# A change to a kernel

A Trainium2 kernel in Tile. Each change is traced through the code before it is run; then its result is given, and at the end why.

## The kernel

This version passes the check below. Parts that the changes do not touch are left out, as marked.

~~~python
from contextlib import ExitStack
import concourse.bass as bass
import concourse.tile as tile
from concourse import mybir
from concourse.bass import ds
from concourse._compat import with_exitstack
from concourse.masks import make_identity
F32 = mybir.dt.float32
F32R = mybir.dt.float32r
F16 = mybir.dt.float16
BF16 = mybir.dt.bfloat16
I32 = mybir.dt.int32
U32 = mybir.dt.uint32
AF = mybir.ActivationFunctionType
ALU = mybir.AluOpType
AX = mybir.AxisListType
N = 625
T = 125
NT = N // T
NP = N + 1
# ... lines 21 to 31 stand in the diff
OVB = 6
ROWS = REG + OVB * 128
# ... lines 34 to 40 stand in the diff
MAGIC = 1.5 * 2.0 ** 23
@with_exitstack
def gps_layer(ctx: ExitStack, tc: tile.TileContext, x, src, dst,
              ws0, wn0, b0, ws1, wn1, b1, wq, wk, wv, wo, bo,
              router_w, w1, w2, sgu, sdown, sgw, out):
    nc = tc.nc
    const = ctx.enter_context(tc.tile_pool(name="const", bufs=1))
    big = ctx.enter_context(tc.tile_pool(name="big", bufs=6))
    wts = ctx.enter_context(tc.tile_pool(name="wts", bufs=3))
    tmp = ctx.enter_context(tc.tile_pool(name="tmp", bufs=5))
    small = ctx.enter_context(tc.tile_pool(name="small", bufs=4))
    psum = ctx.enter_context(tc.tile_pool(name="psum", bufs=8, space=bass.MemoryType.PSUM))
    dram = ctx.enter_context(tc.tile_pool(name="dram", bufs=1, space=bass.MemoryType.DRAM))
    def slot_t(name, dt=F32R):
        t = big.tile([128, KT, NP], dt, name=name, tag="big")
        return t
    def slot_n(name, dt=F32):
        t = big.tile([128, NT, D], dt, name=name, tag="big")
        return t
    def bank(name="ps"):
        return psum.tile([128, 512], F32, name=name, tag="ps")
    def split(srcap, hi, lo, eng=None):
        return (nc.scalar.copy(hi, srcap), (eng or nc.vector).tensor_sub(lo, srcap, hi.bitcast(F32)))
    class Stream:
        def __init__(self, ahead, pair=None):
            self.pair, self.one, self.ready = pair, None, []
# ... lines 67 to 69 left out
        def add(self, ap):
            self.todo.append(ap)
        def load(self, upto):
            while self.loaded < min(upto, len(self.todo), self.stop or upto):
# ... lines 74 to 76 left out
                if self.one is not None:
                    r = self.one
                elif self.more is not None and self.loaded % 2:
                    r = self.more.tile([128, D], F32, name="wmore", tag="wmore", bufs=MORE)
                else:
                    r = wts.tile([128, D], F32, name="wraw", tag="wraw")
# ... lines 83 to 88 left out
        def next(self, eng=None):
            if self.ready:
                return self.ready.pop(0)
            i = self.used
            self.used += 1
            self.load(max(i + self.ahead, i + 1))
            ap = self.todo[i]
            r = self.raw.pop(i)
            if self.pair is not None:
                hi, lo = self.pair[:, i % 2, 0, :], self.pair[:, i % 2, 1, :]
            else:
                hi = wts.tile([128, D], F32R, name="whi", tag="whi")
                lo = wts.tile([128, D], F32R, name="wlo", tag="wlo")
            split(r, hi, lo, eng)
            b = ap.shape[2]
            return (hi.rearrange("p (a b) -> p a b", b=b), lo.rearrange("p (a b) -> p a b", b=b))
# ... lines 105 to 107 left out
    def rows_ap(w, half, u):
        return w.rearrange("(k p) n -> p k n", p=128)[:, 2 * u:2 * u + 2, half * 512:(half + 1) * 512]
    def row_aps(w):
        return [rows_ap(w, half, u) for half in range(2) for u in range(4)]
# ... lines 112 to 114 left out
    def add_ws(w, base=0):
        for o in range(KT):
            st.add(cols_ap(w, base + o))
    def add_ts(w):
        for ap in row_aps(w):
            st.add(ap)
# ... lines 121 to 128 left out
    for o in range(KT):
        st.add(cols_ap(sgu, o))
        st.add(cols_ap(sgu, KT + o))
    def turned_aps(w):
        return [rows_ap(w, half, u) for half, u in TURNED]
    turns, turn_v = None, {}
    def ranked(w, aps, r, i):
        if r not in turn_v:
            turn_v[r] = nc.sync.value_load(turns[0:1, r:r + 1], min_val=0, max_val=NE - 1)
        return aps(w[ds(turn_v[r], 1)].rearrange("e k n -> (e k) n"))[i]
    for r in RANKS:
        for w, aps in ((w1, pair_aps), (w2, row_aps)) if r < WIDE else ((w1, row_aps), (w2, turned_aps)):
            for i in range(8):
                st.add(lambda w=w, aps=aps, r=r, i=i: ranked(w, aps, r, i))
    st.stop = len(st.todo)
    add_ts(sdown)
    def ts_half(xh, xl, accs, first=True, last=True, step=None):
        for u in range(4):
            wh, wl = st.next()
            for t in range(NT):
                c = slice(t * T, (t + 1) * T)
                for k in range(2):
                    kt = 2 * u + k
                    f = first and kt == 0
                    s = last and kt == KT - 1
                    nc.tensor.matmul(accs[t][:T, :], xh[:, kt, c], wh[:, k, :], start=f, stop=False)
                    nc.tensor.matmul(accs[t][:T, :], xh[:, kt, c], wl[:, k, :], start=False, stop=False)
                    nc.tensor.matmul(accs[t][:T, :], xl[:, kt, c], wh[:, k, :], start=False, stop=s)
            if step:
                step(u)
    def ws_tile(xh, xl, accs, parts, last=True, w=None, step=None):
        wh, wl = w or st.next()
        for kt in range(KT):
            for (c0, n), ps in zip(parts, accs):
                c = slice(c0, c0 + n)
                s = last and kt == KT - 1
                nc.tensor.matmul(ps[:, :n], wh[:, kt, :], xh[:, kt, c], start=kt == 0, stop=False)
                nc.tensor.matmul(ps[:, :n], wh[:, kt, :], xl[:, kt, c], start=False, stop=False)
# ... lines 167 to 172 stand in the diff
    nc.vector.memset(warm, 1.0)
# ... lines 174 to 181 stand in the diff
    psw = bank("pswarm")
    for i in range(WARM):
        nc.tensor.matmul(psw, cold[:, :128], cold, start=i == 0, stop=i == WARM - 1)
    mid = edgep.tile([128, 1], F32, name="mid")
    nc.gpsimd.memset(mid, MAGIC)
    def stats(xt, mv, half=None, order=None):
        st6 = half if half is not None else small.tile([128, 2, 6], F32, name="bnst")
        for h in range(2):
            if half is None:
                order(nc.vector.bn_stats(st6[:T, h, :], xt[:, h * 512:(h + 1) * 512]))
        nc.vector.bn_aggr(mv, st6[:T])
    def inv_std(var, y, z, a):
        nc.vector.tensor_scalar(a, var, EPS, None, op0=ALU.add)
# ... lines 195 to 198 left out
        nc.vector.tensor_scalar(z, z, -0.5, 1.5, op0=ALU.mult, op1=ALU.add)
        nc.vector.tensor_mul(y, y, z)
    def normalise(eng, yt, xt, mean, y, z):
        if eng is nc.vector:
            nc.vector.tensor_scalar(yt, xt, mean, y, op0=ALU.subtract, op1=ALU.mult)
        else:
            nc.vector.scalar_tensor_tensor(z, mean, -1.0, y, op0=ALU.mult, op1=ALU.mult)
            nc.scalar.activation(yt, xt, AF.Identity, bias=z, scale=y)
    def by_k(nat):
        return nat.rearrange("p (c k) -> p k c", k=KT)
    def to_t(nat, t, hi, lo, order=None):
        for g in range(2):
            ps = bank("pst").rearrange("p (a b) -> p a b", b=128)
            for k in range(4):
                kt = 4 * g + k
                tr = nc.tensor.transpose(ps[:, k, :T], nat[:, kt], ident[:T, :T])
                if order:
                    order(tr)
            done = split(ps[:, :, :T], hi[:, 4 * g:4 * g + 4, t * T:(t + 1) * T],
                         lo[:, 4 * g:4 * g + 4, t * T:(t + 1) * T])
        return done
    def pad(*tiles):
        for t in tiles:
            nc.vector.memset(t[:, :, N:NP].bitcast(F32), 0.0)
    def recip(dsttile, a, scratch):
        nc.vector.reciprocal(dsttile, a)
        nc.vector.scalar_tensor_tensor(scratch, dsttile, -1.0, a, op0=ALU.mult, op1=ALU.mult)
        nc.vector.tensor_scalar(scratch, scratch, 2.0, None, op0=ALU.add)
# ... lines 227 to 233 stand in the diff
        keep(nc.sync.dma_start(xts[:T, t, :], x[t * T:(t + 1) * T, :]))
# ... lines 235 to 241 stand in the diff
    lnv = const.tile([128, NT, 2], F32, name="lnv")
    lnt = const.tile([128, 3, NT], F32, name="lnt")
    def first_stats(t):
        stats(xts[:T, t, :], lnv[:T, t, :], order=keep)
    def first_norm(a, b):
        inv_std(lnv[:T, a:b, 1], lnt[:T, 0, a:b], lnt[:T, 1, a:b], lnt[:T, 2, a:b])
        y, z = lnt[:T, 0, :], lnt[:T, 1, :]
        nc.vector.scalar_tensor_tensor(z[:, a:b], lnv[:T, a:b, 0], -1.0, y[:, a:b], op0=ALU.mult, op1=ALU.mult)
        for t in range(a, b):
            xt = xts[:T, t, :]
            if t % 2:
                nc.scalar.activation(xt, xt, AF.Identity, bias=z[:, t:t + 1], scale=y[:, t:t + 1])
            else:
# ... lines 255 to 271 stand in the diff
        first_norm(0, 2)
        first_stats(2)
# ... lines 274 to 281 stand in the diff
    def keys_back(o):
        ke = kbuf[:, o % 3, :N]
        for t0, n in ((0, 3), (3, 2)):
            ps = bank("pskt").rearrange("p (a b) -> p a b", b=128)
            for t in range(n):
                nc.tensor.transpose(ps[:T, t, :], ke[:, (t0 + t) * T:(t0 + t + 1) * T], ident)
            nc.scalar.copy(knat[:T, t0:t0 + n, o * 128:(o + 1) * 128], ps[:T, :n, :])
    def keys_exp(o):
        ke = kbuf[:, o % 3, :N]
        mx = small.tile([128, 2], F32, name="mx")
        nc.vector.reduce_max(mx[:, 0:1], ke, axis=AX.X)
        nc.vector.tensor_scalar(mx[:, 1:2], mx[:, 0:1], -1.0, None, op0=ALU.mult)
        nc.scalar.activation(ke, ke, AF.Exp, bias=mx[:, 1:2], accum_out=ksum[:, o:o + 1])
    wks, kps = {}, [None]
    def keys_step(s):
# ... lines 297 to 299 left out
        if s in (0, 2, 4):
            wks[o] = st.next(nc.gpsimd)
        if (o, i, h) == (1, 1, 0):
            wks[3] = st.next(nc.gpsimd)
        if i == 0 and h == 0 and 2 < o < 2 * KT - 1:
            wks[o + 1] = st.next(nc.gpsimd if o < KT else None)
        if h == 0:
            kps[0] = bank("psk")
        wh, wl = wks[o]
        c0, n = ((0, 2 * T), (2 * T, NP - 2 * T))[i] if o < 3 else PARTS[i]
        c, ps = slice(c0, c0 + n), kps[0]
        for kt in range(4 * h, 4 * h + 4):
            nc.tensor.matmul(ps[:, :n], wh[:, kt, :], xnh[:, kt, c], start=kt == 0, stop=False)
            nc.tensor.matmul(ps[:, :n], wh[:, kt, :], xnl[:, kt, c], start=False, stop=False)
            nc.tensor.matmul(ps[:, :n], wl[:, kt, :], xnh[:, kt, c], start=False, stop=kt == KT - 1)
        if h == 1:
            n = min(n, N - c0)
            if o < KT:
                nc.scalar.copy(kbuf[:, o % 3, c0:c0 + n], ps[:, :n])
            else:
                nc.scalar.activation(hself[:, o - KT, c0:c0 + n], ps[:, :n], AF.Identity,
                                     bias=b0t[:, o - KT:o - KT + 1])
    ks = [0]
    def keys_steps(n):
        for _ in range(n):
            k = ks[0]
            ks[0] += 1
            if 8 <= k < 4 * KT + 8 and k % 4 == 0:
                keys_exp((k - 8) // 4)
            if 12 <= k < 4 * KT + 12 and k % 4 == 0:
                keys_back((k - 12) // 4)
            if k < 8 * KT:
                keys_step(k)
    with tc.high_priority():
        keys_steps(4)
        first_stats(3)
        first_stats(4)
        first_norm(2, NT)
        first_turn(2, keep)
# ... lines 339 to 423 stand in the diff
    psb = bank("psb")
# ... lines 425 to 466 stand in the diff
            nc.tensor.transpose(ps[:, t, :T], degs[:T, 2, t0 + t:t0 + t + 1].to_broadcast([T, 128]), ident[:T, :T])
        nc.scalar.copy(dinv[:, t0 * T:(t0 + n) * T].rearrange("p (a b) -> p a b", b=T), ps[:, :n, :T])
    xsd = dram.tile([ROWS, D], F32, name="xsd")
    ysd = dram.tile([ROWS, D], F32, name="ysd")
    zt = const.tile([128, 256], F32, name="zt")
    zrows = [(xsd, r) for r in range(0, ROWS, 256)] + [(ysd, r) for r in range(REG, ROWS, 256)]
    def fill():
        for i, (buf, r) in enumerate(zrows):
            if i:
                nc.gpsimd.memset(zt, 0.0)
            else:
                nc.gpsimd.tensor_scalar(zt, hself[:, 7, :256], 0.0, 0.0, op0=ALU.max, op1=ALU.min)
            nc.gpsimd.dma_start(buf[r:r + 256, :].rearrange("(p a) (c d) -> p (a c) d", p=128, d=256),
                                zt[:, None, :].to_broadcast([128, 8, 256]))
    fill()
    qt = slot_t("qt", F32)
    def queries_back(half, t, q):
        qf = q.rearrange("p h d -> p (h d)")
        pt = bank("psqt").rearrange("p (a b) -> p a b", b=128)
        for k in range(4):
            nc.tensor.transpose(pt[:, k, :T], qf[:T, k * 128:(k + 1) * 128], ident[:T, :T])
        nc.scalar.copy(qt[:, 4 * half:4 * half + 4, t * T:(t + 1) * T], pt[:, :, :T])
    def queries(half, accs):
        for t in range(NT):
            ps = accs[t][:T, :].rearrange("p (h d) -> p h d", d=64)
            q = tmp.tile([128, 8, 64], F32, name="q", tag="tmp")
            qm = small.tile([128, 3, 8], F32, name="qm")
            nc.vector.reduce_max(qm[:T, 0, :], ps, axis=AX.X)
            nc.vector.tensor_tensor(q[:T], ps, qm[:T, 0, :, None].to_broadcast([T, 8, 64]), op=ALU.subtract)
            nc.scalar.activation(q[:T], q[:T], AF.Exp)
            nc.vector.reduce_sum(qm[:T, 0, :], q[:T], axis=AX.X)
            recip(qm[:T, 1, :], qm[:T, 0, :], qm[:T, 2, :])
# ... lines 499 to 522 stand in the diff
    for half in range(2):
        accs = [bank("psv") for _ in range(NT)]
        ts_half(xnh, xnl, accs, step=lambda u: values_step(half, u))
        vnat = vnat or slot_n("vnat")
        for t in range(NT):
            (nc.scalar.copy if t % 2 else nc.vector.tensor_copy)(
# ... lines 529 to 535 stand in the diff
        for t in range(NT):
            c = slice(o * 128, (o + 1) * 128)
            nc.tensor.matmul(ps[:, :128], knat[:T, t, c], vnat[:T, t, c], start=t == 0, stop=t == NT - 1)
        for h in range(2):
            r = slice(h * 64, (h + 1) * 64)
            nc.vector.tensor_scalar(cbd[r, o, r], ps[r, r], krs[r, o:o + 1], None, op0=ALU.mult)
    aoh, aol = slot_t("aoh"), slot_t("aol")
    for o in range(KT):
        for c0, n in PARTS:
            n = min(n, N - c0)
            ps = bank("psa")
            nc.tensor.matmul(ps[:, :n], cbd[:, o, :], qt[:, o, c0:c0 + n], start=True, stop=True)
            split(ps[:, :n], aoh[:, o, c0:c0 + n], aol[:, o, c0:c0 + n])
    bsums = big.tile([128, 2, D], F32, name="bsums", tag="big")
    bsum = bsums[:, 0, :]
    nc.gpsimd.dma_start(bsum[:T], b1[None, :].to_broadcast([T, D]))
    nc.gpsimd.dma_start(bsums[:T, 1, :], bo[None, :].to_broadcast([T, D]))
    nc.gpsimd.tensor_add(bsum[:T], bsum[:T], bsums[:T, 1, :])
    accd = dram.tile([N, D], F32, name="accd")
    for half in range(2):
        hs = slice(half * 512, (half + 1) * 512)
        accs = [bank("pso") for _ in range(NT)]
        ts_half(aoh, aol, accs)
        for t in range(NT):
            xr = tmp.tile([128, 512], F32, name="xr", tag="tmp")
            nc.gpsimd.dma_start(xr[:T], x[t * T:(t + 1) * T, hs])
            nc.gpsimd.tensor_add(xr[:T], xr[:T], bsum[:T, hs])
            nc.vector.tensor_add(xr[:T], accs[t][:T, :], xr[:T])
            nc.gpsimd.dma_start(accd[t * T:(t + 1) * T, hs], xr[:T])
    def neighbours(xh, xl, gh, gl):
        for half in range(2):
            hs = slice(half * 512, (half + 1) * 512)
            accs = [bank("psg") for _ in range(NT)]
            ts_half(xh, xl, accs)
            for t in range(NT):
# ... lines 571 to 582 stand in the diff
        nc.vector.scalar_tensor_tensor(htl[:, o, :N], hr[:, :N], 0.0, hth[:, o, :N].bitcast(F32),
                                       op0=ALU.max, op1=ALU.subtract)
    hrs = None
    for group in ((0, 1, 2), (3, 4, 5), (6, 7)):
        accs = {o: [bank("psag") for _ in PARTS] for o in group}
        def part(o, s, g, a, start=False, stop=False):
            for (c0, n), ps in zip(PARTS, accs[o]):
                nc.tensor.matmul(ps[:, :n], g[:T, s, o * 128:(o + 1) * 128], a[:T, s, c0:c0 + n],
                                 start=start, stop=stop)
        for o in group:
            part(o, 0, g0h, ath, start=True)
# ... lines 594 to 604 stand in the diff
            for (c0, n), ps in zip(PARTS, accs[o]):
                c = slice(c0, min(c0 + n, N))
                nc.vector.tensor_mul(hr[:, c], ps[:, :min(n, N - c0)], dinv[:, c])
            nc.vector.tensor_add(hr[:, :N], hr[:, :N], hself[:, o, :N])
            nc.scalar.activation(hth[:, o, :N], hr[:, :N], AF.Relu)
# ... lines 610 to 613 left out
    g1h, g1l = slot_n("g1h", F32R), slot_n("g1l", F32R)
    neighbours(hth, htl, g1h, g1l)
    x2 = slot_n("x2")
    for half in range(2):
        hs = slice(half * 512, (half + 1) * 512)
        accs = [bank("psx") for _ in range(NT)]
        ts_half(hth, htl, accs)
# ... lines 621 to 626 stand in the diff
            to_t(by_k(xfn[:T, t, :]), t, xfh, xfl, tc.keep_in_program_order)
    def last_mean(group, before=(), after={}):
        accs = {t: [bank("psm") for _ in range(2)] for t in group}
        def mean(t, s, a, g, start=False, stop=False):
            for h in range(2):
                nc.tensor.matmul(accs[t][h][:T, :], a[:T, s, t * T:(t + 1) * T], g[:T, s, h * 512:(h + 1) * 512],
                                 start=start, stop=stop)
        for t in group:
            mean(t, 0, ath, g1h, start=True)
# ... lines 636 to 647 stand in the diff
                xh = x2[:T, t, h * 512:(h + 1) * 512]
                nc.vector.scalar_tensor_tensor(xh, accs[t][h][:T, :], degs[:T, 2, t:t + 1], xh,
                                               op0=ALU.mult, op1=ALU.add)
                nc.vector.bn_stats(xst[:T, t, h, :], xh)
            last_norm(t)
            turn(after.get(t, ()))
    xfh, xfl, xfn = slot_t("xfh"), slot_t("xfl"), slot_n("xfn")
    pad(xfh, xfl)
    def last_norm(t):
        stats(None, lnv[:T, t, :], xst[:, t])
        y, z, a = (lnt[:T, i, t:t + 1] for i in range(3))
        inv_std(lnv[:T, t, 1:2], y, z, a)
        normalise(nc.scalar if t < NT - 1 else nc.vector, by_k(xfn[:T, t, :]),
# ... lines 661 to 666 stand in the diff
    nc.gpsimd.memset(rwf, 0.0)
    nc.gpsimd.dma_start(rwf[:, :, 0:NE], router_w.rearrange("(k p) e -> p k e", p=128))
    nc.gpsimd.dma_start(rwf[:, :, NE:NE + 1], sgw.rearrange("(k p) e -> p k e", p=128))
    rwp = late.tile([128, KT, 2, 10], F32R, name="rwp")
    rwz = late.tile([128, KT, 2, 10], F32R, name="rwz")
    split(rwf, rwp[:, :, 0, :], rwp[:, :, 1, :])
    nc.gpsimd.memset(rwz.bitcast(F32), 0.0)
    nc.gpsimd.tensor_copy(rwz[:, :, 0, :], rwp[:, :, 0, :].bitcast(F32))
    lgt = late.tile([20, NP], F32, name="lgt")
    def logits():
        for c0, n in PARTS:
            ps = bank("psr")
            c = slice(c0, c0 + n)
# ... lines 680 to 683 left out
    SPARTS = ((0, 3 * T - 1), (3 * T - 1, NP - 3 * T + 1))
    def shared_mul(o, g, u):
        for i, (c0, n) in enumerate(SPARTS):
            n = min(n, N - c0)
            sx = tmp.tile([128, 3 * T], F32, name="sgt", tag="tmp")
            nc.scalar.activation(sx[:, :n], g[i][:, :n], AF.Silu)
            nc.vector.tensor_mul(sx[:, :n], sx[:, :n], u[i][:, :n])
            split(sx[:, :n], sth[:, o, c0:c0 + n], stl[:, o, c0:c0 + n])
    wg, wu = st.next(), st.next()
    ga, up = [bank("psga")], [bank("psup")]
    ws_tile(xfh, xfl, ga, SPARTS[:1], w=wg)
    turn((3,))
    ws_tile(xfh, xfl, up, SPARTS[:1], w=wu)
    to_t(by_k(xfn[:T, 4, :]), 4, xfh, xfl)
    ga.append(bank("psga"))
    up.append(bank("psup"))
# ... lines 700 to 705 left out
    nc.gpsimd.iota(it8, pattern=[[1, NE]], base=0, channel_multiplier=0,
                   allow_small_or_imprecise_dtypes=True)
    onesb = late.tile([128, 128], BF16, name="onesb")
    nc.vector.memset(onesb, 1.0)
    before = late.tile([128, 128], BF16, name="before")
    jp = late.tile([128, 128], F32, name="jp")
    nc.gpsimd.iota(jp, pattern=[[1, 128]], base=0, channel_multiplier=-1,
                   allow_small_or_imprecise_dtypes=True)
    nc.vector.tensor_scalar(before, jp, 0.0, None, op0=ALU.is_gt)
    def rt(name, *shape, dt=F32):
        return late.tile([128, *shape], dt, name=name)
    bc = lambda ap, n: ap[:, :, None].to_broadcast([T, NT, n])
    b8 = lambda ap: ap[:, None, :].to_broadcast([T, NT, NE])
# ... lines 719 to 723 left out
    def expert_load(row, blocks):
        xb = late.tile([128, 2, D], F32, name="xb")
        if blocks == 1:
            after_scatters(nc.gpsimd.dma_start(xb[:, 0, :], xsd[ds(row, 128), :]))
        else:
            for q in range(4):
                after_scatters(nc.gpsimd.dma_start(
                    xb[q * 32:(q + 1) * 32].rearrange("r b f -> r (b f)").rearrange("r (t f) -> r t f", f=256),
                    xsd[ds(row, 256), q * 256:(q + 1) * 256].rearrange("(t r) f -> r t f", r=32)))
        return xb
    def expert_in(xb, blocks):
        xs = big.tile([128, 2, KT, 128 * blocks], F32R, name="xs", tag="big")
        if blocks == 1:
            for g in range(2):
                ps = bank("psxt").rearrange("p (a b) -> p a b", b=128)
                for k in range(4):
                    nc.tensor.transpose(ps[:, k, :], by_k(xb[:, 0, :])[:, 4 * g + k], ident)
                split(ps, xs[:, 0, 4 * g:4 * g + 4, :], xs[:, 1, 4 * g:4 * g + 4, :])
        else:
            for b in range(2):
                rows = xb[:, b, :].rearrange("p (t c k) -> p t k c", k=KT, c=32)
                for g in range(2):
                    k = slice(4 * g, 4 * g + 4)
                    raw = tmp.tile([128, 4, 128], F32, name="raw", tag="tmp")
                    tc.keep_in_program_order(nc.vector.transpose(
                        raw.rearrange("p k (t r) -> p t k r", r=32), rows[:, :, k]))
                    split(raw, xs[:, 0, k, b * 128:(b + 1) * 128], xs[:, 1, k, b * 128:(b + 1) * 128], nc.gpsimd)
# ... lines 751 to 755 left out
    r8 = lambda ap, n=T: ap[:, None, :].to_broadcast([n, NE, NE])
    c8 = lambda ap, n=T: ap[:, :, None].to_broadcast([n, NE, NE])
    turns = rt("turns", NE, dt=I32)
    for o in range(1, KT):
        if o == 2:
            lg, lgl = rt("lg", NT, 10), rt("lgl", NT, 10)
            pst = bank("pslt").rearrange("p (t e) -> p t e", e=32)
            for t in range(NT):
                nc.tensor.transpose(pst[:T, t, :20], lgt[:20, t * T:(t + 1) * T], ident[:20, :20])
            nc.scalar.copy(lgl[:T], pst[:T, :NT, 10:20])
# ... lines 766 to 768 left out
            nc.vector.reduce_max(pm[:T], lg[:T, :, :NE], axis=AX.X)
            nc.vector.tensor_tensor(prob[:T], lg[:T, :, :NE], bc(pm[:T], NE), op=ALU.subtract)
            nc.scalar.activation(prob[:T], prob[:T], AF.Exp)
            nc.vector.reduce_sum(pm[:T], prob[:T], axis=AX.X)
            recip(pq[:T], pm[:T], pscr[:T])
            nc.vector.tensor_tensor(prob[:T], prob[:T], bc(pq[:T], NE), op=ALU.mult)
# ... lines 775 to 786 left out
            hot = rt("hot", NT, NE, dt=BF16)
            nc.vector.tensor_add(hot[:T], oh[0][:T], oh[1][:T])
        if o == 3:
# ... lines 790 to 805 left out
            base, cap = rt("base", NE), rt("cap", NE)
# ... lines 807 to 878 left out
        for half in range(2):
# ... lines 880 to 887 left out
        for b, acc in enumerate(accs):
# ... lines 889 to 897 left out
    def expert_narrow(row, xs, nxt, between=None):
        he = big.tile([128, 2, KT, 128], F32R, name="he", tag="big")
        s = [None, None]
        def turn(g):
# ... lines 902 to 905 left out
        for half in range(2):
            acc = bank("pse")
# ... lines 908 to 912 left out
            s[half] = tmp.tile([128, 512], F32, name="set", tag="tmp")
            nc.scalar.activation(s[half], acc, AF.Silu)
        r = between() if between else None
        accs = [bank("psy") for _ in range(2)]
        for i, (half, u) in enumerate(TURNED):
# ... lines 918 to 921 left out
        for half in range(2):
# ... lines 923 to 938 left out
    with tc.If(n_over > 0):
        with tc.For_i(0, n_over, 1) as j:
            ej = nc.values_load(oi[0:1, ds(j, 1)], min_val=0, max_val=NE - 1)
            row = REG + j * 128
# ... lines 943 to 956 left out
    for half in range(2):
        hs = slice(half * 512, (half + 1) * 512)
        accs = [bank("psz") for _ in range(NT)]
# ... lines 960 to 991 left out
~~~

## The check

Each version is built for the chip and then run in the instruction-level simulator with its race detector on. The run must end, and the outputs must be finite and agree with the reference within bounds. A version can fail by a data race, a semaphore race, a deadlock, NaN or inf, wrong values, a read of memory that it has not written, or a refusal by the build. The simulator fills memory that was never written with NaN and refuses most reads of bytes that still belong to an earlier tile. Tile gives a tile its slot at its first write; tiles of one tag take their slots in the order in which the code first writes them, while other ready work may be reordered; a deadlock over slots is found when the kernel is built. The race detector takes semaphore waits and drains, with what follows from them, as order. Queue order serves between TensorE's matmuls and transposes, except in the row-tile case below; on another engine it does not order a compute instruction's write after an earlier compute instruction's read, whatever the distance. It also counts as data races, when nothing orders them, two engines on one PSUM bank and 32-partition quadrant, reads included; two matmuls from different row tiles of one tiling mode into one bank and quadrant; and two Pool instructions in which different Q7 cores both read or both write the same 16 partitions, the cores being counted from each operand's start partition. A wait on an engine's compute instruction covers its earlier compute instructions. Most reads of SBUF or PSUM bytes last written under another tensor's name are refused, padding included.

## Change 1, to the kernel above

~~~diff
--- before.py
+++ after.py
@@ -21,11 +21,11 @@
 D = 1024
 KT = D // 128
 E = 20000
-SUB = 5
-NSUB = E // (T * SUB)
-GS = 6
-NG = -(-NSUB // GS)
+NG = 10
+CH = E // (T * NG)
+WIN = 128
 HW = 313
+RING = 22
 NE = 8
 WIDE = 6
 REG = 128 * (NE + WIDE)
@@ -34,7 +34,6 @@
 TURNED = [(half, 2 * g + u) for g in range(2) for half in range(2) for u in range(2)]
 RANKS = (0, 1, 2, 6, 3, 4, 5, 7)
 WARM = 20
-SW = 2
 MORE = 3
 PARTS = ((0, 314), (314, 312))
 EPS = 1e-5
@@ -167,6 +166,8 @@
                 nc.tensor.matmul(ps[:, :n], wl[:, kt, :], xh[:, kt, c], start=False, stop=s)
             if step:
                 step()
+    at_ctx = ExitStack()
+    atp = at_ctx.enter_context(tc.tile_pool(name="atp", bufs=1))
     edge_ctx = ExitStack()
     edgep = edge_ctx.enter_context(tc.tile_pool(name="edgep", bufs=1))
     warm = const.tile([1, 1], F32, name="warm")
@@ -174,8 +175,8 @@
     nc.scalar.activation(warm, warm, AF.Sqrt)
     ident = const.tile([128, 128], F32, name="ident")
     make_identity(nc, ident)
-    iota = edgep.tile([128, N], F16, name="iota")
-    nc.gpsimd.iota(iota, pattern=[[1, N]], base=0, channel_multiplier=0,
+    iota = edgep.tile([128, NP], F16, name="iota")
+    nc.gpsimd.iota(iota, pattern=[[1, NP]], base=0, channel_multiplier=0,
                    allow_small_or_imprecise_dtypes=True)
     cold = edgep.tile([128, 512], BF16, name="cold")
     nc.vector.memset(cold, 0.0)
@@ -227,7 +228,7 @@
         nc.vector.tensor_mul(dsttile, dsttile, scratch)
     xnh, xnl = slot_t("xnh"), slot_t("xnl")
     pad(xnh, xnl)
-    ei = big.tile([128, 2, SUB * T], I32, name="ei", tag="big")
+    ei = big.tile([128, 2, CH * T], I32, name="ei", tag="big")
     xts = big.tile([128, NT, D], F32, name="xts", tag="big")
     keep = tc.keep_in_program_order
     def load_x(t):
@@ -235,7 +236,7 @@
     for t in range(2):
         load_x(t)
     for i, e in enumerate((src, dst)):
-        keep(nc.sync.dma_start(ei[:NSUB, i, :], e.rearrange("(p c) -> p c", p=NSUB)))
+        keep(nc.sync.dma_start(ei[:NG, i, :], e.rearrange("(p c) -> p c", p=NG)))
     st.load(1)
     for t in range(2, NT):
         load_x(t)
@@ -255,17 +256,18 @@
                 nc.vector.tensor_scalar(xt, xt, lnv[:T, t, 0:1], y[:, t:t + 1], op0=ALU.subtract, op1=ALU.mult)
     def first_turn(t, order=None):
         return to_t(xts[:T, t, :].rearrange("p (k c) -> p k c", c=128), t, xnh, xnl, order)
-    edges = big.tile([128, 4, SUB * T], F32, name="edges", tag="big")
-    nc.scalar.copy(edges[:NSUB, 0:2, :], ei[:NSUB])
-    edt = edgep.tile([128, 2 * SUB, NSUB], F32, name="edt")
-    sval = edgep.tile([128, SUB, NSUB], F32, name="sval")
-    nval = edgep.tile([128, SUB, NSUB], F32, name="nval")
-    pse = bank("psed").rearrange("p (a b) -> p a b", b=NSUB)
-    for i in range(2 * SUB):
-        nc.tensor.transpose(pse[:T, i, :], edges[:NSUB, i // SUB, (i % SUB) * T:(i % SUB + 1) * T],
-                            ident[:NSUB, :NSUB])
-    nc.scalar.copy(edt[:T], pse[:T, :2 * SUB, :])
-    esrc, edst = edt[:T, :SUB, :], edt[:T, SUB:, :]
+    edges = big.tile([128, 2, CH * T], F32, name="edges", tag="big")
+    nc.scalar.copy(edges[:NG], ei[:NG])
+    edt = edgep.tile([128, 2 * CH, NG], F32, name="edt")
+    pse = bank("psed")[:, :2 * CH * NG].rearrange("p (a b) -> p a b", b=NG)
+    for i in range(2 * CH):
+        nc.tensor.transpose(pse[:T, i, :], edges[:NG, i // CH, (i % CH) * T:(i % CH + 1) * T], ident[:NG, :NG])
+    nc.scalar.copy(edt[:T], pse[:T])
+    esrc, edst = edt[:T, :CH, :], edt[:T, CH:, :]
+    psf = bank("psf")
+    nc.tensor.transpose(psf[:, :NG], edges[:NG, 1, 0:1].to_broadcast([NG, 128]), ident[:NG, :NG])
+    first_dst = edgep.tile([128, NG], F32, name="first_dst")
+    nc.scalar.copy(first_dst, psf[:, :NG])
     with tc.high_priority():
         for t in range(2):
             first_stats(t)
@@ -274,8 +276,8 @@
         for t in range(2):
             first_turn(t)
     shared = big.tile([128, 8 * NP], F32, name="shared", tag="big")
-    araw = shared[:, :NT * NP].rearrange("p (j s) -> p j s", s=NP)
-    kbuf = shared[:, NT * NP:].rearrange("p (i s) -> p i s", s=NP)
+    cnts = shared[:, :NG * NP // 2].bitcast(F16).rearrange("p (g s) -> p g s", s=NP)
+    kbuf = shared[:, 5 * NP:].rearrange("p (i s) -> p i s", s=NP)
     ksum = const.tile([128, KT], F32, name="ksum")
     krs = const.tile([128, KT], F32, name="krs")
     kscr = const.tile([128, KT], F32, name="kscr")
@@ -339,85 +341,54 @@
         keys_steps(2)
         first_turn(3, keep)
         last = first_turn(4, keep)
-    ext = const.tile([32, 8], F32, name="ext")
-    keep(nc.vector.reduce_max(ext[:NSUB, 0:1], edges[:NSUB, 1, :], axis=AX.X))
-    keep(nc.vector.tensor_reduce(ext[:NSUB, 1:2], edges[:NSUB, 1, :], axis=AX.X, op=ALU.min))
-    nc.vector.tensor_scalar(ext[:NSUB, 2:4], ext[:NSUB, 0:2], float(T), None, op0=ALU.is_ge)
-    for j in range(2, NT):
-        nc.vector.scalar_tensor_tensor(ext[:NSUB, 2:4], ext[:NSUB, 0:2], float(j * T), ext[:NSUB, 2:4],
-                                       op0=ALU.is_ge, op1=ALU.add)
-    hi, lo, gap, one = (ext[:NSUB, c:c + 1] for c in (2, 3, 4, 5))
-    nc.vector.tensor_sub(gap, hi, lo)
-    nc.vector.tensor_scalar(one, gap, 1.0, float(NT), op0=ALU.is_ge, op1=ALU.mult)
-    nc.vector.tensor_scalar(gap, gap, 2.0, float(2 * NT - 1), op0=ALU.is_ge, op1=ALU.mult)
-    nc.vector.scalar_tensor_tensor(one, one, lo, gap, op0=ALU.add, op1=ALU.max)
-    keep(nc.gpsimd.tensor_scalar(sval[:T], esrc, float(HW), None, op0=ALU.is_ge))
-    keep(nc.gpsimd.tensor_scalar(nval[:T], sval[:T], -float(HW), None, op0=ALU.mult))
-    keep(nc.gpsimd.tensor_add(esrc, esrc, nval[:T]))
-    keep(nc.gpsimd.tensor_scalar(sval[:T], sval[:T], 4095.0, 1.0, op0=ALU.mult, op1=ALU.add))
-    nsrc = edgep.tile([128, SUB, NSUB], F32, name="nsrc")
-    keep(nc.gpsimd.tensor_scalar(nsrc[:T], esrc, -1.0, None, op0=ALU.mult))
-    keep(nc.gpsimd.tensor_scalar(nval[:T], sval[:T], -1.0, None, op0=ALU.mult))
-    zeros = edgep.tile([128, 128], F16, name="zeros")
-    start = edgep.tile([128, HW], F16, name="start")
-    nc.gpsimd.memset(zeros, 0.0)
-    nc.gpsimd.memset(start, -16.0)
-    onesh = edgep.tile([128, 128], F16, name="onesh")
-    nc.gpsimd.memset(onesh, 1.0)
+    packed = edgep.tile([128, CH, NG], F32, name="packed")
+    second = edgep.tile([128, CH, NG], F32, name="second")
+    keep(nc.gpsimd.tensor_scalar(packed[:T], esrc, float(HW), None, op0=ALU.is_ge))
+    keep(nc.gpsimd.tensor_scalar(second[:T], packed[:T], -float(HW), None, op0=ALU.mult))
+    keep(nc.gpsimd.tensor_add(esrc, esrc, second[:T]))
+    keep(nc.gpsimd.tensor_scalar(packed[:T], packed[:T], 4095.0, 1.0, op0=ALU.mult, op1=ALU.add))
+    keep(nc.gpsimd.tensor_sub(edst, edst, first_dst[:T, None, :].to_broadcast([T, CH, NG])))
+    row = edgep.tile([128, 1], F32, name="row")
+    keep(nc.gpsimd.iota(row, pattern=[[0, 1]], base=0, channel_multiplier=1, allow_small_or_imprecise_dtypes=True))
+    wdst = edgep.tile([128, NG], F32, name="wdst")
+    keep(nc.gpsimd.tensor_scalar(wdst, first_dst, row, None, op0=ALU.add))
+    hot = big.tile([128, RING, WIN + HW + 1], F16, name="hot", tag="big")
+    spread_to = edgep.tile([128, NG, NP], F16, name="spread_to")
+    def one_hot(h, dcol, i, g):
+        nc.vector.tensor_scalar(h[:T, :WIN], iota[:T, :WIN], dcol[:, i, g:g + 1], None, op0=ALU.is_equal)
+        nc.vector.tensor_scalar(h[:T, WIN:WIN + HW], iota[:T, :HW], esrc[:, i, g:g + 1], packed[:T, i, g:g + 1],
+                                op0=ALU.is_equal, op1=ALU.mult)
+    def count(ps, h, i):
+        nc.tensor.matmul(ps[:, :HW], h[:T, :WIN], h[:T, WIN:WIN + HW], start=i == 0, stop=i == CH - 1)
+    def unpack(ps, low, high):
+        ct = edgep.tile([128, HW], F32, name="ct", bufs=2)
+        nc.scalar.activation(ct, ps[:, :HW], AF.Identity, bias=mid, scale=2.0 ** -12)
+        nc.vector.tensor_scalar(high, ct, MAGIC, None, op0=ALU.subtract)
+        nc.vector.scalar_tensor_tensor(low, high, -4096.0, ps[:, :HW], op0=ALU.mult, op1=ALU.add)
+    def counts(g):
+        return cnts[:, g, :HW], cnts[:, g, HW:]
+    pa, made, counted = [None], [0], [0]
+    def one_hots(n):
+        for _ in range(n):
+            c = made[0]
+            if c < NG * CH:
+                made[0] += 1
+                one_hot(hot[:, c % RING, :], edst, c % CH, c // CH)
+    def count_chunks(n):
+        for _ in range(n):
+            c = counted[0]
+            if c == NG * CH:
+                return
+            counted[0] += 1
+            g, i = c // CH, c % CH
+            if i == 0:
+                pa[0] = bank("pa")
+            count(pa[0], hot[:, c % RING, :], i)
+            if i == CH - 1:
+                unpack(pa[0], *counts(g))
+                nc.vector.tensor_scalar(spread_to[:, g, :], iota, wdst[:, g:g + 1], None, op0=ALU.is_equal)
     with tc.high_priority():
-        keys_steps(5)
-        psl = bank("pssel")
-        keep(nc.tensor.transpose(psl[:1, :NSUB], ext[:NSUB, 5:6], ident[:NSUB, :NSUB]))
-        sel = const.tile([1, NSUB], I32, name="sel")
-        nc.vector.tensor_copy(sel, psl[:1, :NSUB])
-        keys_steps(1)
-    hotb = big.tile([128, 2 * SUB, N + HW], F16, name="hotb", tag="big")
-    hotc = edgep.tile([128, SUB, N + HW], F16, name="hotc")
-    pa = []
-    def hot(u, i):
-        if u % 3 == 2:
-            return hotc[:T, i, :]
-        return hotb[:T, u % 3 * SUB + i, :]
-    def one_hots(u):
-        for i in range(SUB):
-            ohd, ohs = hot(u, i)[:, :N], hot(u, i)[:, N:]
-            nc.vector.tensor_scalar(ohd, iota[:T], edst[:, i, u:u + 1], None, op0=ALU.is_equal)
-            v = sval[:T, i, u:u + 1]
-            if u > 1 and i in (2, 4):
-                ab = edgep.tile([128, HW], F16, name="ab", bufs=4)
-                nc.scalar.activation(ab[:T], iota[:T, :HW], AF.Abs, bias=nsrc[:T, i, u:u + 1])
-                nc.scalar.activation(ohs, ab[:T], AF.Relu, bias=v, scale=nval[:T, i, u:u + 1])
-            else:
-                eng = nc.gpsimd if u > 2 and i == 1 and u % 2 else nc.vector
-                eng.tensor_scalar(ohs, iota[:T, :HW], esrc[:, i, u:u + 1], v, op0=ALU.is_equal, op1=ALU.mult)
-    def count(u):
-        if u % GS == 0:
-            pa[:] = [bank("pa") for _ in range(NT)]
-            for j in range(NT):
-                nc.tensor.matmul(pa[j][:T, 511:], zeros[:T, :T], start[:T, :1], start=True, stop=False)
-        v = nc.tensor.value_load(sel[0:1, u:u + 1], min_val=0, max_val=2 * NT - 1)
-        for arm in tc.Switch({mybir.EngineType.PE: v}, 2 * NT):
-            for i in range(SUB):
-                h = hot(u, i)
-                for j in (arm,) if arm < NT else (arm - NT, arm - NT + 1) if arm < 2 * NT - 1 else range(NT):
-                    nc.tensor.matmul(pa[j][:T, :HW], h[:, j * T:(j + 1) * T], h[:, N:], start=False, stop=False)
-        if u % GS == GS - 1 or u == NSUB - 1:
-            for j in range(NT):
-                nc.tensor.matmul(pa[j][:T, :HW], onesh[:T, :T], start[:T], start=False, stop=True)
-            for j in range(NT):
-                ct = edgep.tile([128, 2, HW], F32, name="ct", bufs=4)
-                c1, c0 = ct[:T, 0, :], ct[:T, 1, :]
-                nc.scalar.activation(c1, pa[j][:T, :HW], AF.Identity, bias=mid[:T], scale=2.0 ** -12)
-                a0, a1 = araw[:T, j, :HW], araw[:T, j, HW:NP]
-                if u < GS:
-                    nc.vector.tensor_scalar(a1, c1, MAGIC, None, op0=ALU.subtract)
-                    nc.vector.tensor_scalar(c0, a1, -4096.0, 16.0 * T * NG, op0=ALU.mult, op1=ALU.add)
-                    nc.vector.tensor_add(a0, c0, pa[j][:T, :HW])
-                else:
-                    nc.vector.tensor_scalar(c1, c1, MAGIC, None, op0=ALU.subtract)
-                    nc.vector.scalar_tensor_tensor(c0, c1, -4096.0, pa[j][:T, :HW], op0=ALU.mult, op1=ALU.add)
-                    nc.gpsimd.tensor_add(a0, a0, c0)
-                    nc.gpsimd.tensor_add(a1, a1, c1)
+        keys_steps(6)
     b0n = const.tile([KT, 128], F32, name="b0n")
     nc.gpsimd.dma_start(b0n, b0.rearrange("(k p) -> k p", p=128))
     b0t = const.tile([128, KT], F32, name="b0t")
@@ -425,42 +396,91 @@
     nc.tensor.transpose(psb[:, :KT], b0n, ident[:KT, :KT])
     nc.vector.tensor_copy(b0t, psb[:, :KT])
     with tc.issue_after(last[0].ins), tc.issue_after(last[1].ins):
-        for u in range(3):
-            one_hots(u)
+        one_hots(RING - 4)
     knat = slot_n("knat")
     hself = slot_t("hself", F32)
-    for u in range(NSUB):
-        if 2 < u + 2 < NSUB:
-            one_hots(u + 2)
-        keys_steps(((1,1,2,2,1,1) if u < GS else (4, 2, 1, 1, 1, 1))[u % GS])
-        count(u)
     while ks[0] < 8 * KT:
         keys_steps(1)
-    edge_ctx.close()
-    at_ctx = ExitStack()
-    atp = at_ctx.enter_context(tc.tile_pool(name="atp", bufs=1))
+        one_hots(4)
+        count_chunks(4)
     ath = atp.tile([128, NT, NP], F32R, name="ath")
-    atl = atp.tile([128, NT, NP], F32R, name="atl")
     degs = const.tile([128, 4, NT], F32, name="degs")
-    def degrees():
-        for j in range(NT):
-            nc.vector.reduce_sum(degs[:T, 0, j:j + 1], araw[:T, j, :N], axis=AX.X)
+    two = const.tile([128, 2], F32R, name="two")
+    nc.vector.memset(two.bitcast(F32), 1.0)
+    def spread(s):
+        for c0 in (0, HW):
+            ps = bank("psat")
+            for g in range(NG):
+                nc.tensor.matmul(ps[:T, :HW], cnts[:, g, s * T:(s + 1) * T], spread_to[:, g, c0:c0 + HW],
+                                 start=g == 0, stop=g == NG - 1)
+            nc.scalar.copy(ath[:T, s, c0:c0 + HW], ps[:T, :HW])
+    def inverse_degrees():
         nc.vector.tensor_scalar(degs[:T, 1, :], degs[:T, 0, :], 1.0, None, op0=ALU.max)
         recip(degs[:T, 2, :], degs[:T, 1, :], degs[:T, 3, :])
-        nc.vector.reduce_max(degs[:T, 3, 0:1], degs[:T, 0, :], axis=AX.X)
-    many = const.tile([1, 1], I32, name="many")
-    dinv = const.tile([128, NP], F32, name="dinv")
-    def adjacency(j, s0, n):
-        ps = bank("psat").rearrange("p (a b) -> p a b", b=128)
-        for s in range(n):
-            nc.tensor.transpose(ps[:T, s, :T], araw[:T, j, (s0 + s) * T:(s0 + s + 1) * T], ident[:T, :T])
-        c = slice(j * T, (j + 1) * T)
-        split(ps[:T, :n, :T], ath[:T, s0:s0 + n, c], atl[:T, s0:s0 + n, c])
-    def most():
-        ps = bank("psdm")
-        nc.tensor.transpose(ps[:1, :T], degs[:T, 3, 0:1], ident[:T, :T])
-        nc.vector.reduce_max(degs[:1, 3, 1:2], ps[:1, :T], axis=AX.X)
-        nc.vector.tensor_scalar(many, degs[:1, 3, 1:2], 4096.0, None, op0=ALU.is_ge)
+    def degrees():
+        ps = bank("psdg")
+        for t in range(NT):
+            for s in range(NT):
+                nc.tensor.matmul(ps[:T, 2 * t:2 * t + 2], ath[:T, s, t * T:(t + 1) * T], two[:T],
+                                 start=s == 0, stop=s == NT - 1)
+        nc.vector.tensor_copy(degs[:T, 0, :], ps[:T, :2 * NT].rearrange("p (t k) -> p t k", k=2)[:, :, 0])
+        inverse_degrees()
+    rare = const.tile([1, 1], I32, name="rare")
+    def look():
+        nc.vector.reduce_sum(degs[:T, 3, 0:1], degs[:T, 0, :], axis=AX.X)
+        nc.vector.reduce_max(degs[:T, 3, 1:2], degs[:T, 0, :], axis=AX.X)
+        ps = bank("psdm").rearrange("p (a b) -> p a b", b=128)
+        for k in range(2):
+            nc.tensor.transpose(ps[:1, k, :T], degs[:T, 3, k:k + 1], ident[:T, :T])
+        few = const.tile([1, 2], F32, name="few")
+        nc.vector.reduce_sum(few[:, 0:1], ps[:1, 0, :T], axis=AX.X)
+        nc.vector.reduce_max(few[:, 1:2], ps[:1, 1, :T], axis=AX.X)
+        nc.vector.tensor_scalar(few[:, 0:1], few[:, 0:1], float(E), None, op0=ALU.is_lt)
+        nc.vector.scalar_tensor_tensor(rare, few[:, 1:2], 4096.0, few[:, 0:1], op0=ALU.is_ge, op1=ALU.add)
+    ard = dram.tile([NT * WIN, NP], F32, name="ard")
+    atd = dram.tile([N, NP], F32R, name="atd")
+    def recount():
+        acc = tmp.tile([128, NP], F32, name="acc", tag="tmp")
+        sep = tmp.tile([128, 2, HW], F32, name="sep", tag="tmp")
+        nc.vector.tensor_tensor(edst, edst, first_dst[:T, None, :].to_broadcast([T, CH, NG]), op=ALU.add)
+        with tc.For_i(0, NT, 1) as r:
+            nc.vector.memset(acc, 0.0)
+            for g in range(NG):
+                ps = bank("pa")
+                for i in range(CH):
+                    h = tmp.tile([128, WIN + HW + 1], F16, name="hrare", tag="tmp")
+                    one_hot(h, edst, i, g)
+                    count(ps, h, i)
+                unpack(ps, sep[:, 0, :], sep[:, 1, :])
+                nc.vector.tensor_add(acc, acc, sep.rearrange("p a s -> p (a s)"))
+            nc.gpsimd.dma_start(ard[ds(r * WIN, WIN), :], acc)
+            nc.vector.tensor_scalar(edst, edst, float(WIN), None, op0=ALU.subtract)
+        for j in range(NT):
+            aj = tmp.tile([128, NP], F32, name="aj", tag="tmp")
+            nc.gpsimd.dma_start(aj[:T], ard[j * T:(j + 1) * T, :])
+            for s0, n in ((0, 3), (3, 2)):
+                ps = bank("psat").rearrange("p (a b) -> p a b", b=128)
+                for s in range(n):
+                    nc.tensor.transpose(ps[:T, s, :T], aj[:T, (s0 + s) * T:(s0 + s + 1) * T], ident[:T, :T])
+                c = slice(j * T, (j + 1) * T)
+                al = tmp.tile([128, 3, T], F32R, name="al", tag="tmp")
+                split(ps[:T, :n, :T], ath[:T, s0:s0 + n, c], al[:T, :n, :])
+                for s in range(n):
+                    nc.gpsimd.dma_start(atd[(s0 + s) * T:(s0 + s + 1) * T, c], al[:T, s, :])
+        for t in range(NT):
+            pt = bank("psdt")
+            for s in range(NT):
+                al = tmp.tile([128, T + 1], F32R, name="al", tag="tmp")
+                nc.gpsimd.dma_start(al[:T, :T], atd[s * T:(s + 1) * T, t * T:(t + 1) * T])
+                nc.tensor.matmul(pt[:T, :2], ath[:T, s, t * T:(t + 1) * T], two[:T], start=s == 0, stop=False)
+                nc.tensor.matmul(pt[:T, :2], al[:T, :T], two[:T], start=False, stop=s == NT - 1)
+            nc.vector.tensor_copy(degs[:T, 0, t:t + 1], pt[:T, 0:1])
+        inverse_degrees()
+    def low_part(s):
+        al = tmp.tile([128, NP], F32R, name="al", tag="tmp")
+        nc.gpsimd.dma_start(al[:T, :N], atd[s * T:(s + 1) * T, :N])
+        nc.vector.memset(al[:T, N:NP].bitcast(F32), 0.0)
+        return al
     def inverse(t0, n):
         ps = bank("psd").rearrange("p (a b) -> p a b", b=128)
         for t in range(n):
@@ -499,24 +519,31 @@
             nc.vector.tensor_tensor(q[:T], q[:T], qm[:T, 1, :, None].to_broadcast([T, 8, 64]), op=ALU.mult)
             yield half, t, q
     accs = [bank("psq") for _ in range(NT)]
-    ts_half(xnh, xnl, accs)
+    ts_half(xnh, xnl, accs, step=lambda u: [spread(s) for s in ((0,), (1,), (2,), (3, 4))[u]])
     back = iter(list(queries(0, accs)))
+    def queries_step(u):
+        for a in (next(back, None), next(back, None)):
+            if a:
+                queries_back(*a)
+        if u == 0:
+            degrees()
+        elif u == 1:
+            look()
     accs = [bank("psq") for _ in range(NT)]
-    ts_half(xnh, xnl, accs, step=lambda u: [queries_back(*a) for a in (next(back, None), next(back, None)) if a])
+    ts_half(xnh, xnl, accs, step=queries_step)
     back = iter(list(queries(1, accs)))
-    degrees()
-    for a in (ath, atl):
-        nc.gpsimd.memset(a[:T, :, N:NP].bitcast(F32), 0.0)
-    turn = [(j, s0, n) for j in range(NT) for s0, n in ((0, 3), (3, 2))]
+    rare_v = nc.values_load(rare[0:1, 0:1], min_val=0, max_val=2)
+    with tc.If(rare_v > 0, preferred_fallthrough_block=False):
+        recount()
+    edge_ctx.close()
+    mid_ctx = ExitStack()
+    midp = mid_ctx.enter_context(tc.tile_pool(name="midp", bufs=1))
+    dinv = midp.tile([128, NP], F32, name="dinv")
     def values_step(half, u):
         if half == 0:
             for a in (next(back, None), next(back, None)):
                 if a:
                     queries_back(*a)
-            for a in turn[4 * u:4 * u + 4]:
-                adjacency(*a)
-        elif u == 1:
-            most()
         elif u > 1:
             inverse(*((0, 3), (3, 2))[u - 2])
     vnat = None
@@ -529,7 +556,7 @@
                 vnat[:T, t, half * 512:(half + 1) * 512], accs[t][:T, :])
     recip(krs, ksum, kscr)
     nc.vector.tensor_scalar(krs, krs, 0.125, None, op0=ALU.mult)
-    cbd = const.tile([128, KT, 128], F32, name="cbd")
+    cbd = midp.tile([128, KT, 128], F32, name="cbd")
     nc.gpsimd.memset(cbd, 0.0)
     for o in range(KT):
         ps = bank("psc")
@@ -571,12 +598,18 @@
                 split(accs[t][:T, :], gh[:T, t, hs], gl[:T, t, hs])
     g0h, g0l = slot_n("g0h", F32R), slot_n("g0l", F32R)
     neighbours(xnh, xnl, g0h, g0l)
-    many_v = nc.tensor.value_load(many[0:1, 0:1], min_val=0, max_val=1)
-    def lows(emit, both):
-        for arm in tc.Switch({mybir.EngineType.PE: many_v}, 2):
-            both()
-            if arm:
-                emit()
+    with tc.If(rare_v > 0, preferred_fallthrough_block=False):
+        for s in range(NT):
+            al = low_part(s)
+            for o in range(KT):
+                for c0, n in PARTS:
+                    ps = bank("pslo")
+                    c = slice(c0, min(c0 + n, N))
+                    nc.tensor.matmul(ps[:, :n], g0h[:T, s, o * 128:(o + 1) * 128], al[:T, c0:c0 + n],
+                                     start=True, stop=True)
+                    lt = tmp.tile([128, NP], F32, name="lt", tag="tmp")
+                    nc.vector.tensor_mul(lt[:, c], ps[:, :min(n, N - c0)], dinv[:, c])
+                    nc.vector.tensor_add(hself[:, o, c], hself[:, o, c], lt[:, c])
     hth, htl = slot_t("hth"), slot_t("htl")
     pad(hth, htl)
     def hidden_low(o, hr):
@@ -594,11 +627,6 @@
         for o in group:
             part(o, 0, g0l, ath)
             for s in range(1, NT):
-                if (o, s) == (group[0], SW):
-                    lows(lambda: [part(i, j, g0h, atl) for i in group for j in range(NT)],
-                         lambda: [part(o, j, g, ath) for j in range(1, SW) for g in (g0h, g0l)])
-                if o == group[0] and s < SW:
-                    continue
                 part(o, s, g0h, ath)
                 part(o, s, g0l, ath, stop=s == NT - 1)
             hr = tmp.tile([128, NP], F32, name="hr", tag="tmp")
@@ -621,6 +649,16 @@
         for t in range(NT):
             nc.gpsimd.dma_start(x2[:T, t, hs], accd[t * T:(t + 1) * T, hs])
             nc.vector.tensor_add(x2[:T, t, hs], accs[t][:T, :], x2[:T, t, hs])
+    with tc.If(rare_v > 0, preferred_fallthrough_block=False):
+        for s in range(NT):
+            al = low_part(s)
+            for t in range(NT):
+                for half in range(2):
+                    hs = slice(half * 512, (half + 1) * 512)
+                    ps = bank("pslo")
+                    nc.tensor.matmul(ps[:T, :], al[:T, t * T:(t + 1) * T], g1h[:T, s, hs], start=True, stop=True)
+                    nc.vector.scalar_tensor_tensor(x2[:T, t, hs], ps[:T, :], degs[:T, 2, t:t + 1], x2[:T, t, hs],
+                                                   op0=ALU.mult, op1=ALU.add)
     xst = const.tile([128, NT, 2, 6], F32, name="xst")
     def turn(tiles):
         for t in tiles:
@@ -636,12 +674,8 @@
         for t in group:
             mean(t, 0, ath, g1l)
             for s in range(1, NT):
-                if (t, s) == (group[0], SW):
-                    lows(lambda: [mean(i, j, atl, g1h) for i in group for j in range(NT)],
-                         lambda: [mean(t, j, ath, g) for j in range(1, SW) for g in (g1h, g1l)])
+                if (t, s) == (group[0], 2):
                     turn(before)
-                if t == group[0] and s < SW:
-                    continue
                 mean(t, s, ath, g1h)
                 mean(t, s, ath, g1l, stop=s == NT - 1)
             for h in range(2):
@@ -661,6 +695,7 @@
                   x2[:T, t, :].rearrange("p (k c) -> p k c", k=KT), lnv[:T, t, 0:1], y, z)
     last_mean((0, 1, 2))
     last_mean((3, 4), (0,), {3: (1, 2)})
+    mid_ctx.close()
     at_ctx.close()
     late = ctx.enter_context(tc.tile_pool(name="late", bufs=1))
     rwf = late.tile([128, KT, 10], F32, name="rwf")
~~~

### Trace

1. Hunks in order.
- Constants: SUB, NSUB, GS and SW go; NG=10, CH=20000/(125*10)=16, WIN=128, RING=22.
- `atp` opens before `edgep`; `iota` grows to NP=626 columns.
- `ei` and `edges` become [128,2,2000]; `edt` [128,32,10]; `first_dst` is new, from bank `psf`.
- `shared` is split into `cnts` (F16) and `kbuf`.
- The `sel` switch and `hotb`/`hotc` are replaced by a ring `hot` (tag big), `unpack` and `spread_to`.
- The edge loop is new; `ath` comes from `spread` matmuls; `atl` goes; degrees come from matmuls with `two`; `look`, `recount` and `low_part` are new.
- Three `tc.If(rare_v > 0 ...)` blocks are added; `dinv` and `cbd` move to `midp`; the `lows` switches go.

2. Edge layout. Row g of `edges` holds edges 2000g to 2000g+1999, and the transpose for i puts edge 2000g+125i+p at `edt[p, i, g]`. Bank use is 32*10=320 fp32, within 512. Each transpose only overwrites, so clearing bits in the bank harms nothing. `psf` transposes a [10,128] broadcast to [128,10], so `first_dst` has all 128 partitions written. The operand `ident[:NG, :NG]` fits K=10.

3. Does `cnts` overlap `kbuf`? NG*NP//2=3130 floats equals 5*NP, where `kbuf` begins, and three NP rows follow up to 8*NP. Bitcast gives 6260 halves, which is 10*626. `counts(g)` covers 0..312 and 313..625, so every byte that `spread` reads is written over 128 partitions by `unpack`. The regions are disjoint.

4. Ring. Before the loop `one_hots(RING - 4)` makes chunks 0..17. Trip 0 makes 18..21 and counts 0..3. Trip 1 makes 22..25, rewriting ring entries 0..3, whose chunks are counted earlier in program order. At trip n the last chunk made is 21+4n; its predecessor in that ring entry is 4n-1, already counted. The keys steps printed before the loop are 4+2+6=12, leaving 52 trips; 52*4=208 exceeds 160, so all groups finish, and the last chunk made is capped by `if c < NG * CH`. Cross-engine waits come from Tile's access tracking.

5. Arithmetic. `packed` is 1 or 4096, exact in fp16. PSUM holds low+4096*high with low+high at most 2000, hence below 2^24. `ct` rounds (low+4096*high)/4096 at MAGIC's unit spacing; low below 2048 rounds to high. Then `low = -4096*high + ps`, with one PSUM input and one SBUF input, legal on VectorE. Results up to 2000 are exact in F16. The F16 writes go to SBUF, not PSUM.

6. Windows. `one_hot` compares iota 0..127 with dst-first_dst, so an edge outside a window is dropped. Are any? The removed code chose tiles from each slice's minimum and maximum dst, which suggests sorted dst; a group of 2000 would then span about 62 nodes on average. The inputs are not printed. The drop is also caught: `look` compares the degree sum with E, and `recount` runs when it is smaller. Neither branch relies on unsorted input passing silently.

7. `spread`. K=128 over window rows, M=125, N=313, both operands F16; c0=0 and 313 cover all 626 columns, so the removed memset of the pad column is replaced. Column 625 matches only window rows past node 624, where counts are zero. `wdst` is at most 624+127=751, exact in F16 iota. Degrees: `two` is [T,2], outputs `ps[:T, 2t:2t+2]`, each group finished before the next `start`, so clearing earlier bits costs nothing; the Trainium skill's PSUM page says `first_mm` clears bits, not data.

8. Big slots. First writes run xnh, xnl, xts, ei, edges, shared, then hot, knat, hself, qt against six slots. `ei` frees after the copy, `edges` after its transposes, `xts` after the turns. Then xnh, xnl, shared, hot, knat, hself are six. `qt` needs `hot` (freed at chunk 159) or `shared` (freed after spread), neither waiting on `qt`. `hot` takes 22*442*2=19448 B, under the 20480 B of `xts`.

9. PSUM slots. During `ts_half` five `psq` banks are open and `psat` rotates through three; in the second half `psqt`, `psdg` and `psdm` share the three. None holds while awaiting another's accumulation. In the edge loop one `pa`, one `psk` and the `pskt` pair are four.

10. Space. Added: `ath` 12520 B beside edgep and `spread_to` 12520 B inside it. Removed: `hotc` 9380, two `ct` of four (old 10016, now 2504), `ab` 2504, plus 6600 B of `dinv` and `cbd` leaving const. Growth is absent or small. Pool nesting is LIFO: atp, edgep closed, midp closed, atp closed.

11. Rare blocks: tmp slots. `back = iter(list(queries(1, accs)))` leaves five `q` tiles in tag tmp, which has five bufs; their readers `queries_back` stand after the first If, in `values_step`. Inside, `acc`, `sep` and `hrare` want tmp slots. Is that a cycle? The transposes read only `q` and `ident` and write `pt` and `qt`; nothing in `recount` feeds them. If the scheduler may take them as ready work before the block, five slots free and no cycle exists. If code after the block is pinned behind it, the slots never free and the build reports a deadlock. The block being a discrete unit forbids interleaving inside it, not ready work moving ahead of it. No printed line makes the cycle certain, so this remains the main risk.

12. Rare blocks: other operands. `al` in F32R is moved through `atd` by GpSimd; the DMA page says a float32r destination casts and that casting is SWDGE only, which holds here. `low_part` writes 0..N and the pad before use. The second and third blocks come when the q tiles are gone. With a degree sum of 20000 and small degrees, `rare` is 0 and the blocks are skipped.

13. Pool operations on `esrc`, `edst` and `packed` are elementwise from partition 0, so each Q7 core touches only its own partitions; `row` and `wdst` likewise.

14. Weighing. Values, initialisation, banks and ring reuse close on printed lines. The one open place is step 11, a build deadlock, possible but not certain. The riskiest new data access is the ring rewrite, closed by step 4: the 18-chunk lead plus the four chunks of `one_hots(4)` is 22, no more than RING, so each rewritten entry's chunk is counted earlier in program order. The forecast is a pass, with deadlock as the leading alternative.

Verdict before the run: it passes the check (chance of passing: 66 in 100).

### Result

The version deadlocked.

~~~text
DeadlockException: Deadlock detected!
Tile whi_3619 (needed by I-3621, InstTensorCopy from kernel.py::62) is waiting for a slot of tag 'whi' (without tag= or offset=, a tile's tag is its name) of pool 'wts' (bufs=3); all of that tag's slots are held by whi_3481, whi_3529, whi_3577.
Tile acc_2536 (needed by I-2535, BassTileConditionalBlock from kernel.py::536) is waiting for a slot of tag 'tmp' of pool 'tmp' (bufs=5); all of that tag's slots are held by q_2466, q_2477, q_2488, q_2499, q_2510.
Tile wraw_3664 (needed by I-3665, InstDMACopy from kernel.py::83) is waiting for a slot of tag 'wraw' (without tag= or offset=, a tile's tag is its name) of pool 'wts' (bufs=3); all of that tag's slots are held by wraw_3527, wraw_3575, wraw_3617.
If the tiles on a line above must be live at the same time, raise bufs= for their tag or give some of them another tag.
  line 1022, in kernel: with _tile.TileContext(nc) as tc:
~~~

## Trying a fix

Step 11 found it: `acc_2536`, needed by block I-2535, waits for `tmp` (bufs=5), held by `q_2466` to `q_2510`, whose `queries_back` readers stand after the block. The second half's transposes must precede the first `tc.If`; the `whi` and `wraw` lines likely follow from this.

~~~diff
--- before.py
+++ after.py
@@ -532,5 +532,6 @@
     accs = [bank("psq") for _ in range(NT)]
     ts_half(xnh, xnl, accs, step=queries_step)
-    back = iter(list(queries(1, accs)))
+    for a in queries(1, accs):
+        queries_back(*a)
     rare_v = nc.values_load(rare[0:1, 0:1], min_val=0, max_val=2)
     with tc.If(rare_v > 0, preferred_fallthrough_block=False):
@@ -541,9 +542,5 @@
     dinv = midp.tile([128, NP], F32, name="dinv")
     def values_step(half, u):
-        if half == 0:
-            for a in (next(back, None), next(back, None)):
-                if a:
-                    queries_back(*a)
-        elif u > 1:
+        if half == 1 and u > 1:
             inverse(*((0, 3), (3, 2))[u - 2])
     vnat = None
~~~

Every `q` tile now has its last reader before the first block, so all five `tmp` slots can come free for `acc`, `sep` and the rotating `hrare`. `qt` already has its slot from the first half, and `psqt` banks are emptied by ScalarE copies. The later blocks meet no unread `tmp` tile in the printed lines. What remains is whatever the deadlock hid: nested loop allocation or a race in the counting; a pass is likelier than not. Chance of passing: 66 in 100.

The patched version passed the check.

The patched version passes and was not run on a chip. This confirms that emptying the five `q` tiles before the block removes the deadlock; the run did not test the two hunks apart. The patch cures the fault. The code no longer places those transposes among the first half of the value products.

"must precede the first `tc.If`" is too strong: the message also offers a larger `bufs=` for the tag, or another tag for some of its tiles. Neither was run.

## Why change 1 failed

Step 11's open question is settled by a second tag. In `queries_back`, `pt = bank("psqt")` takes tag `ps`, and so do the `pa`, `psat` and `psdt` banks inside `recount`. The section "The check" gives the rule: tiles of one tag are first written in code order. Readers printed after the block therefore could not overtake it. The message shows no such `ps` edge, so that edge is read from the code.

Before the change no block that needs `tmp` stood between these tiles and their readers.

On a chip. The build stops while the instructions are being ordered, so no program exists and nothing reaches a chip.

The trace in hindsight. Step 11 found the right block, tag and five holders, and named the deadlock as the main risk, but it left the question open. "Nothing in `recount` feeds them" looked only at data, and "No printed line makes the cycle certain" was false. The forecast of a pass rested on the transposes moving ahead as ready work, while the first-write order of their PSUM banks could be read from `bank`, which always uses `tag="ps"`.

Step 9 shares the miss: it counted live `ps` banks but never followed the tag's order through the conditional block.

Step 12's remark that the blocks are skipped when `rare` is 0 cannot help here, since slots are assigned at build whichever way the branch goes.

The counts in steps 4 and 8 hold when redone: a 52-trip loop, 19448 B for `hot`. The patched version left both alone.

To carry over. When a conditional block that allocates pool tiles is inserted between a tile's writer and its last readers, list the holders of each tag the block needs, and check whether those readers first write a tile of any tag that the block also uses. If they do, and the block itself first writes a tile of that tag, they cannot be moved ahead of the block, and the build deadlocks where the held slots leave the block too few of a tag.
